# A change to a kernel

A Trainium2 kernel in Tile. Each change is traced through the code before it is run; then its result is given, and at the end why.

## The inputs

From the reference program:

~~~python
kernel_name = 'mk_sandwich_d1_jaxref_r4_b2c2d7'
_drawn_inputs = setup_inputs
def setup_inputs(seed: int=0):
    np.random.seed(seed)
    _w = jnp.asarray
    def _L0_attn_setup():
        import jax, jax.numpy as jnp
        import numpy as np
        import math
        B, T, D = (4, 1024, 512)
        H = 16
        HD = D // H
        L = 64
        K_TOP = 4
        key = jax.random.key(seed)
        ks = jax.random.split(key, 10)
        lim = 1.0 / math.sqrt(D)
        u = lambda k, shape: jax.random.uniform(k, shape, jnp.float32, -lim, lim)
        return {'hidden_states': jax.random.normal(ks[0], (B, T, D), jnp.float32), 'Wq': u(ks[1], (D, D)), 'bq': u(ks[2], (D,)), 'Wk': u(ks[3], (D, D)), 'bk': u(ks[4], (D,)), 'Wv': u(ks[5], (D, D)), 'bv': u(ks[6], (D,)), 'Wo': u(ks[7], (D, D)), 'bo': u(ks[8], (D,)), 'latent_keys': jax.random.normal(ks[9], (L, D), jnp.float32) * 0.1}
    _L0_attn_in = _L0_attn_setup()
    def _L0_ffn_setup():
        import jax, jax.numpy as jnp
        import numpy as np
        D_MODEL = 512
        D_EXPERT = 2048
        EPS = 1e-08
        def ternary_quant(w):
            scale = jnp.mean(jnp.abs(w)) + EPS
            q = jnp.clip(jnp.round(w / scale), -1.0, 1.0) * scale
            return w + jax.lax.stop_gradient(q - w)
        key = jax.random.key(seed)
        k_x, k_up, k_gate, k_down = jax.random.split(key, 4)
        std_in = 1.0 / np.sqrt(D_MODEL)
        std_exp = 1.0 / np.sqrt(D_EXPERT)
        return {'x': jax.random.normal(k_x, (4, 512, D_MODEL), dtype=jnp.float32), 'W_up': jax.random.normal(k_up, (D_EXPERT, D_MODEL), dtype=jnp.float32) * std_in, 'W_gate': jax.random.normal(k_gate, (D_EXPERT, D_MODEL), dtype=jnp.float32) * std_in, 'W_down': jax.random.normal(k_down, (D_MODEL, D_EXPERT), dtype=jnp.float32) * std_exp}
    _L0_ffn_in = _L0_ffn_setup()
    _d = {'L0_attn_hidden_states': _L0_attn_in['hidden_states'], 'L0_attn_Wq': _L0_attn_in['Wq'], 'L0_attn_bq': _L0_attn_in['bq'], 'L0_attn_Wk': _L0_attn_in['Wk'], 'L0_attn_bk': _L0_attn_in['bk'], 'L0_attn_Wv': _L0_attn_in['Wv'], 'L0_attn_bv': _L0_attn_in['bv'], 'L0_attn_Wo': _L0_attn_in['Wo'], 'L0_attn_bo': _L0_attn_in['bo'], 'L0_attn_latent_keys': _L0_attn_in['latent_keys'], 'L0_ffn_W_up': _L0_ffn_in['W_up'], 'L0_ffn_W_gate': _L0_ffn_in['W_gate'], 'L0_ffn_W_down': _L0_ffn_in['W_down']}
    _x0 = _d['L0_attn_hidden_states']
    _d['L0_attn_hidden_states'] = jax.random.normal(jax.random.fold_in(jax.random.key(seed), 1), (2, 2048, 512), dtype=_x0.dtype)
    del _x0
    return _d
def setup_inputs(seed=0):
    import zlib
    import numpy as np
    out = dict(_drawn_inputs(seed))
    spreads = {}
    factors = {'L0_attn_bq': 3.303}
    for name, (base, spread) in spreads.items():
        noise = np.random.default_rng([zlib.crc32(name.encode()), seed]).standard_normal(out[name].shape)
        drawn = base * np.exp(spread * noise) if base else spread * noise
        out[name] = jnp.asarray(drawn.astype(out[name].dtype))
    for name, factor in factors.items():
        out[name] = (out[name] * factor).astype(out[name].dtype)
    return out
~~~

## The kernel

This version passes the check below.

~~~python
import math
import re
from contextlib import ExitStack
import concourse.bass as bass
import concourse.tile as tile
from concourse import mybir
from concourse.masks import make_identity
from concourse._compat import with_exitstack
F32 = mybir.dt.float32
F32R = mybir.dt.float32r
BF16 = mybir.dt.bfloat16
AF = mybir.ActivationFunctionType
ALU = mybir.AluOpType
AX = mybir.AxisListType
P = 128
H = 16
HD = 32
L = 64
K_TOP = 4
LN_EPS = 1e-5
QUANT_EPS = 1e-8
MAGIC = 1.5 * 2.0**23
PAD = -3.0e38
TAKEN = -3.2e38
FIRST_STEPS = """
ast0 ast1 ast2 ars0 ast3 aap1 ars1 aap0 atr1 aap2 atr0 acp1 aap3 atr2 acp0 atr3 acp2 acp3 q0 v1
qc0 bh bl nst1 nst2 l0 su0 nst0 q1 lc0 nst3 su1 m0 nrs lc1 su2 r0 su3 q2 qc1 nap2 e0 nap0 su5 nap1
nap3 m1 l1 qc2 su6 r1 q3 su7 lc2 lc3 m2 e1 ntr1 n1 qc3 ntr3 ncp1 v0 ncp3 m3 sg2 n0 sg4 sg5 r3 t0
ntr0 tc0 ob0 sg6 ob1 sg7 r2 t1 ob2 tc1 e3 y0 ncp0 n3 e2 l2 yc0 n2 o1_0 lc5 lc4 o0_0 sd1 m5 t3
sd2 t2 r5 o2_0 tc2 ob3 sd3 o3_0 tc3 m4 e5 y1 sd0 r4 l3 yc1 o2_1 lc7 sd8 m7 o1_1 e4 o0_1 sd9 n4
sd5 v2 n5 lc6 sd6 sd7 m6 sg1 t5 r6 sg0 t4 o3_1 tc4 v3 tc5 r7 e6 sd4 sg3 n6 y2 e7 totg yc2 t6 scg
o2_2 tc6 n7 rdg0 su4 o3_2 rdg2 sgg0 totu t7 scu o0_2 tc7 rdu2 sgg2 y3 rdg6 sgu2 ntr2 o1_2 rdg4
yc3 sgg6 o3_3 rdu6 o2_3 ncp2 ost3 sgu6 o1_3 ost2 ors3 nq0 sgg4 ost1 ors2 onm3 rdu0 oap3 onm2
oap2 oad3 ors1 sgu0 o0_3 rdu4 oad2 nqc0 totd nq1 sgu4 fst2 scd frs2 ost0 rdd0 onm1 fap2 oap1
fst3 ors0 ftr2 nqc1 oad1 fhi2 nq2 frs3 sgd0 onm0 flo2 rdd1 fap3 oap0 fst1 sgd1 oad0 frs1 fst0
ftr3 nqc2 fhi3 fap1 nq3 frs0 flo3 fap0 ftr0 nqc3 fhi0 ftr1 flo0 fhi1 flo1
"""
LAST_O = ((0, 3), (1, 3), (2, 3), (3, 3))
RAW_ORDER = (
    ("g", 0), ("g", 2), ("u", 2), ("g", 6), ("u", 6), ("g", 4), ("u", 0), ("u", 4), ("d", 0),
    ("d", 1), ("d", 2), ("u", 1), ("u", 3), ("u", 5), ("u", 7), ("g", 1), ("g", 3), ("g", 5),
    ("g", 7), ("d", 3), ("d", 4), ("d", 5),
)
@with_exitstack
def latent_attention_ternary_glu(
    ctx: ExitStack,
    tc: tile.TileContext,
    x_in: bass.AP,
    wqT: bass.AP,
    wvT: bass.AP,
    woT: bass.AP,
    bqv: bass.AP,
    bo: bass.AP,
    latk: bass.AP,
    latv: bass.AP,
    wuT: bass.AP,
    wgT: bass.AP,
    wdT: bass.AP,
    out: bass.AP,
):
    nc = tc.nc
    NT, D = x_in.shape
    E = wuT.shape[1]
    DC = D // P
    EC = E // P
    TB = 512
    TT = TB // P
    NB = NT // TB
    G = 2 * TT
    HP = P // 2
    wpool = ctx.enter_context(tc.tile_pool(name="weights", bufs=1))
    work = ctx.enter_context(tc.tile_pool(name="work", bufs=2))
    small = ctx.enter_context(tc.tile_pool(name="small", bufs=4))
    dram = ctx.enter_context(tc.tile_pool(name="dram", bufs=3, space=bass.MemoryType.DRAM))
    ps_at = ctx.enter_context(tc.tile_pool(name="ps_at", bufs=2, space=bass.MemoryType.PSUM))
    ps_up = ctx.enter_context(tc.tile_pool(name="ps_up", bufs=1, space=bass.MemoryType.PSUM))
    ps_acc = ctx.enter_context(tc.tile_pool(name="ps_acc", bufs=TT, space=bass.MemoryType.PSUM))
    ctx.enter_context(tc.manual_schedule())
    def at_psum(name):
        return ps_at.tile([P, 512], F32, tag="at", name=name)
    def acc_psum(name):
        return ps_acc.tile([P, D], F32, tag="acc", name=name)
    def transposed(which, b, name, dtype):
        return work.tile([P, DC, TB], dtype, tag=f"{which}{b % 2}", name=name, bufs=1)
    x_tiles = {}
    CH = E // 2
    halves = [(k, h) for k in range(DC) for h in range(2)]
    raw = {}
    late = []
    for q in range(DC):
        w = work.tile([P, D], F32, tag="xa", name=f"raw_d_6_{q}", bufs=TT)
        late.append(w)
    for n, i in RAW_ORDER:
        raw[n, i] = wpool.tile([P, CH], F32, tag="chunk", name=f"raw_{n}_{i}", bufs=6 * DC)
    for q in range(DC):
        raw["d", 6 + q] = late[q]
    count = {"u": 2 * DC, "g": 2 * DC, "d": 2 * DC + 2}
    def load_x(b):
        x_tiles[b] = []
        for t in range(TT):
            xt = work.tile([P, D], F32, tag="x", name=f"x_{b}_{t}", bufs=2 * TT)
            r = b * TB + t * P
            nc.sync.dma_start(out=xt, in_=x_in[r : r + P, :])
            x_tiles[b].append(xt)
    normed = {}
    def load_normed(b):
        for t in range(TT):
            xt = work.tile([P, D], F32, tag="xa", name=f"xa_{b}_{t}", bufs=TT)
            r = b * TB + t * P
            nc.sync.dma_start(out=xt, in_=x_in[r : r + P, :])
            normed[b, t] = xt
    def load_up(n, src):
        for i, (k, h) in enumerate(halves):
            nc.sync.dma_start(
                out=raw[n, i], in_=src[k * P : (k + 1) * P, h * CH : (h + 1) * CH]
            )
    load_x(0)
    wq = wpool.tile([P, DC, D], F32, name="wq")
    wv = wpool.tile([P, DC, D], F32, name="wv")
    wo = wpool.tile([P, DC, D], F32, name="wo")
    bqv_sb = wpool.tile([P, 2, DC], F32, name="bqv_sb")
    bo_sb = wpool.tile([P, D], F32, name="bo_sb")
    lk = wpool.tile([P, DC, 2 * L], F32, name="lk")
    lv = wpool.tile([P, H // 2, HP], F32, name="lv")
    nc.sync.dma_start(out=wq, in_=wqT.rearrange("(c p) n -> p c n", p=P))
    nc.sync.dma_start(out=lk, in_=latk)
    nc.sync.dma_start(out=bqv_sb, in_=bqv)
    nc.sync.dma_start(out=wv, in_=wvT.rearrange("(c p) n -> p c n", p=P))
    nc.sync.dma_start(out=lv, in_=latv)
    nc.sync.dma_start(out=bo_sb, in_=bo.to_broadcast([P, D]))
    load_x(1)
    load_up("u", wuT)
    load_up("g", wgT)
    nc.sync.dma_start(out=wo, in_=woT.rearrange("(c p) n -> p c n", p=P))
    for i in range(count["d"]):
        rows = 2 * P if i < 6 else P
        r = i * 2 * P if i < 6 else 12 * P + (i - 6) * P
        nc.sync.dma_start(
            out=raw["d", i].rearrange("p (c n) -> p c n", n=D),
            in_=wdT[r : r + rows, :].rearrange("(c p) n -> p c n", p=P),
        )
    both = work.tile([P, 2, P], F32, tag="hid", name="ones", bufs=2)
    ones = both[:, 0, :]
    nc.vector.memset(ones, 1.0)
    for i in range(16):
        nc.tensor.matmul(at_psum(f"ones_{i}")[:, :P], lhsT=ones, rhs=ones, start=True, stop=True)
    ident = wpool.tile([P, P], F32, name="ident")
    make_identity(nc, ident)
    minus_half = wpool.tile([P, TT], F32, name="minus_half")
    nc.gpsimd.memset(minus_half, -0.5)
    columns = wpool.tile([P, 10], F32, name="columns")
    minus_magic = columns[:, 0:1]
    nc.gpsimd.memset(minus_magic, -MAGIC)
    tern = {}
    scales = {}
    inverses = {}
    sums = {n: wpool.tile([P, count[n]], F32, name=f"sums_{n}") for n in "ugd"}
    junk = work.tile([P, CH], BF16, tag="hid", name="junk", bufs=2)
    def sum_abs(n, i):
        w = raw[n, i]
        nc.scalar.activation(
            junk[:, : w.shape[-1]], w, AF.Abs, accum_out=sums[n][:, i : i + 1]
        )
    totals = {}
    def total(n):
        totals[n] = at_psum(f"tot_{n}")
        nc.tensor.matmul(
            totals[n][:, : count[n]], lhsT=ones, rhs=sums[n], start=True, stop=True
        )
    def scale(n):
        total = small.tile([P, 1], F32, tag="wtotal", name=f"total_{n}", bufs=1)
        nc.vector.tensor_reduce(total, totals[n][:, : count[n]], AX.X, ALU.add)
        sc = columns[:, 1 + "ugd".index(n) : 2 + "ugd".index(n)]
        nc.vector.tensor_scalar(sc, total, 1.0 / (D * E), QUANT_EPS, ALU.mult, ALU.add)
        scales[n] = sc
        inv = columns[:, 4 + "ugd".index(n) : 5 + "ugd".index(n)]
        nc.vector.reciprocal(inv, sc)
        inverses[n] = inv
    def rounded(n, i):
        w = raw[n, i]
        nc.gpsimd.tensor_scalar(w, w, inverses[n], MAGIC, ALU.mult, ALU.add)
    def sign(n, i):
        j = i if n != "d" or i < 6 else 6 + (i - 6) // 2
        if (n, j) not in tern:
            tern[n, j] = wpool.tile([P, CH], F32R, tag="chunk", name=f"tern_{n}_{j}", bufs=6 * DC)
        q = tern[n, j] if j == i and i < 6 or n != "d" else tern[n, j][:, (i % 2) * D : (i % 2 + 1) * D]
        nc.scalar.activation(q, raw[n, i], AF.Sign, bias=minus_magic)
    class Norm:
        def __init__(self, name):
            self.name = name
            self.mv = small.tile([P, TT, 2], F32, tag="mv", name=f"mv_{name}")
            self.rs = small.tile([P, TT], F32, tag="rs", name=f"rs_{name}")
            self.nm = None
        def stats(self, t, src):
            st = small.tile([P, 6], F32, tag="st", name=f"st_{self.name}_{t}")
            nc.vector.bn_stats(st, src)
            nc.vector.bn_aggr(self.mv[:, t, :], st)
        def rstd(self, lo, hi, scale=None):
            rs = self.rs[:, lo:hi]
            square = 1.0 if scale is None else scale[1]
            nc.gpsimd.tensor_scalar(rs, self.mv[:, lo:hi, 1], square, LN_EPS, ALU.mult, ALU.add)
            nc.gpsimd.tensor_tensor(rs, rs, minus_half[:, : hi - lo], ALU.pow)
            if scale is not None:
                nc.gpsimd.tensor_scalar(rs, rs, scale[0], 0.0, ALU.mult, ALU.add)
        def shift(self, t):
            if self.nm is None:
                self.nm = small.tile([P, TT], F32, tag="nm", name=f"nm_{self.name}", bufs=1)
            nc.vector.scalar_tensor_tensor(
                self.nm[:, t : t + 1], self.mv[:, t, 0:1], -1.0, self.rs[:, t : t + 1],
                ALU.mult, ALU.mult,
            )
        def apply_scalar(self, dst, src, t):
            nc.scalar.activation(
                dst, src, AF.Identity, bias=self.nm[:, t : t + 1], scale=self.rs[:, t : t + 1]
            )
        def apply(self, dst, src, t):
            nc.vector.tensor_scalar(
                dst, src, self.mv[:, t, 0:1], self.rs[:, t : t + 1], ALU.subtract, ALU.mult
            )
    def row(name):
        return work.tile([P, D], F32, tag="row", name=name, bufs=4)
    def transpose_row(h, name):
        pt = at_psum(f"pt_{name}")
        for c in range(DC):
            nc.tensor.transpose(pt[:, c * P : (c + 1) * P], h[:, c * P : (c + 1) * P], ident)
        return pt.rearrange("p (c k) -> p c k", k=P)
    class Attention:
        def __init__(self, b):
            self.b = b
            self.hT = None
            self.attnT = None
            self.norm_a = Norm(f"a{b}")
            self.norm_o = Norm(f"o{b}")
            self.norm_f = Norm(f"f{b}")
            self.rows = {}
            self.qT, self.w, self.top, self.m8, self.left, self.wT, self.pv = ({} for _ in range(7))
            self.po = {}
        def a_stats(self, t):
            self.norm_a.stats(t, normed[self.b, t])
        def a_rstd(self, lo, hi):
            self.norm_a.rstd(lo, hi)
        def a_apply(self, t):
            self.norm_a.apply(normed[self.b, t], normed[self.b, t], t)
        def a_blocks(self, c):
            if c == 0:
                self.da = dram.tile([P, 4, DC, P], F32, tag="da", name=f"da_{self.b}", bufs=2)
            z = work.tile([P, 4, P], F32, tag="w", name=f"za_{self.b}_{c}", bufs=4)
            for t in range(TT):
                nc.vector.transpose(
                    z[:, :, 32 * t : 32 * t + 32],
                    normed[self.b, t][:, c * P : (c + 1) * P].rearrange("p (k j) -> p k j", j=32),
                )
            nc.sync.dma_start(out=self.da[:, :, c, :], in_=z)
        def a_load(self):
            self.hT = transposed("X", self.b, f"hT_{self.b}", F32)
            for k in range(4):
                nc.sync.dma_start(
                    out=self.hT[32 * k : 32 * k + 32, :, :],
                    in_=self.da.rearrange("(a j) k c e -> k j a (c e)", j=32)[k],
                )
        def taken(self, k):
            return self.hT.rearrange("p a (c e) -> p c a e", e=P)[:, k]
        def ordered(self, k):
            return self.hT.rearrange("p a (c t i) -> p c t a i", t=TT, i=32)[:, k]
        def q(self, c):
            nm = f"{self.b}_{c}"
            pq = at_psum(f"pq_{nm}")
            for k in range(DC):
                nc.tensor.matmul(
                    pq, lhsT=wq[:, k, c * P : (c + 1) * P], rhs=self.taken(k),
                    start=(k == 0), stop=(k == DC - 1),
                )
            self.qT[c] = work.tile([P, TB], F32, tag="qT", name=f"qT_{nm}", bufs=1)
            nc.scalar.activation(self.qT[c], pq, AF.Identity, bias=bqv_sb[:, 0, c : c + 1])
        def l(self, c):
            qT = self.qT.pop(c)
            pls = [at_psum(f"pl_{self.b}_{c}_{pr}") for pr in range(2)]
            for t in range(TT):
                for pr in range(2):
                    rows = slice(pr * HP, (pr + 1) * HP)
                    nc.tensor.matmul(
                        pls[pr][:, t * P : (t + 1) * P],
                        lhsT=qT[rows, t * P : (t + 1) * P], rhs=lk[rows, c, :],
                        start=True, stop=True, tile_position=(pr * HP, 0),
                    )
            for pr in range(2):
                i = 2 * c + pr
                self.w[i] = work.tile([P, G, L], F32, tag="w", name=f"w_{self.b}_{i}", bufs=4)
                nc.scalar.activation(
                    self.w[i], pls[pr].rearrange("p (g l) -> p g l", l=L), AF.Copy,
                    scale=1.0 / math.sqrt(HD),
                )
        def m(self, i):
            m8 = small.tile([P, G, 8], F32, tag="m8", name=f"m8_{self.b}_{i}", bufs=2)
            self.m8[i] = m8
            for g in range(G):
                nc.vector.max(m8[:, g, :], self.w[i][:, g, :])
            nc.vector.memset(m8[:, :, K_TOP:8], PAD)
        def r(self, i):
            w, m8 = self.w[i], self.m8.pop(i)
            left = work.tile([P, G, L], F32, tag="left", name=f"left_{self.b}_{i}", bufs=2)
            self.left[i] = left
            for g in range(G):
                nc.vector.match_replace(left[:, g, :], m8[:, g, :], w[:, g, :], TAKEN)
            best = m8[:, :, 0:1]
            nc.vector.tensor_tensor(w, w, best.to_broadcast([P, G, L]), ALU.subtract)
            self.top[i] = small.tile([P, G, K_TOP], F32, tag="top", name=f"top_{self.b}_{i}", bufs=2)
            nc.vector.tensor_tensor(
                self.top[i], m8[:, :, 0:K_TOP], best.to_broadcast([P, G, K_TOP]), ALU.subtract
            )
        def e(self, i):
            nc.scalar.activation(self.top[i], self.top[i], AF.Exp)
            nc.scalar.activation(self.w[i], self.w[i], AF.Exp)
        def n(self, i):
            w = self.w[i]
            ri = small.tile([P, G], F32, tag="ri", name=f"ri_{self.b}_{i}", bufs=2)
            nc.vector.tensor_reduce(ri, self.top.pop(i), AX.X, ALU.add)
            nc.vector.reciprocal(ri, ri)
            nc.vector.scalar_tensor_tensor(
                w, self.left.pop(i), TAKEN, w, ALU.is_equal, ALU.mult
            )
            nc.vector.tensor_tensor(
                w, w, ri.rearrange("p (g o) -> p g o", o=1).to_broadcast([P, G, L]), ALU.mult
            )
        def z(self, i):
            z = work.tile([P, 4, P], F32, tag="left", name=f"z_{self.b}_{i}", bufs=2)
            nc.vector.transpose(
                z.rearrange("p k (t i) -> p t k i", i=32),
                self.w.pop(i).rearrange("p (t h) (b j) -> p t (h b) j", h=2, j=32),
            )
            dz = dram.tile([P, 4, P], F32, tag="dz", name=f"dz_{self.b}_{i}")
            nc.sync.dma_start(out=dz, in_=z)
            self.wT[i] = work.tile([P, TB], F32, tag="wT", name=f"wT_{self.b}_{i}", bufs=2)
            for k in range(4):
                nc.sync.dma_start(
                    out=self.wT[i][32 * k : 32 * k + 32, :].rearrange("j (a e) -> j a e", a=4),
                    in_=dz.rearrange("(a j) k e -> k j a e", j=32)[k],
                )
        def v(self, c, psum=at_psum):
            if self.attnT is None:
                self.attnT = transposed("Y", self.b, f"attnT_{self.b}", F32)
            self.pv[c] = psum(f"pv_{self.b}_{c}")
            for k in range(DC):
                nc.tensor.matmul(
                    self.pv[c], lhsT=wv[:, k, c * P : (c + 1) * P], rhs=self.ordered(k),
                    start=(k == 0), stop=False,
                )
        def y(self, c):
            self.y_pe(c)
            nc.scalar.activation(
                *self.sorted(self.attnT[:, c, :], self.pv.pop(c)), AF.Identity,
                bias=bqv_sb[:, 1, c : c + 1],
            )
        def sorted(self, dst, src):
            return dst, src
        def y_pe(self, c):
            for pr in range(2):
                nc.tensor.matmul(
                    self.pv[c][pr * HP : (pr + 1) * HP, :], lhsT=lv[:, 2 * c + pr, :],
                    rhs=self.wT.pop(2 * c + pr), start=False, stop=True,
                    tile_position=(0, pr * HP),
                )
        def o(self, t, chunks=range(DC), psum=at_psum):
            if t not in self.po:
                self.po[t] = psum(f"po_{self.b}_{t}")
            for c in chunks:
                nc.tensor.matmul(
                    self.po[t], lhsT=self.attnT[:, c, t * P : (t + 1) * P], rhs=wo[:, c, :],
                    start=(c == 0), stop=(c == DC - 1),
                )
        def o_bias(self, t):
            o = self.rows["o", t] = row(f"o_{self.b}_{t}")
            nc.vector.tensor_tensor(o, self.po.pop(t), bo_sb, ALU.add)
            self.norm_o.stats(t, o)
        def o_rstd(self, lo, hi):
            self.norm_o.rstd(lo, hi)
        def o_apply(self, t, engine=nc.gpsimd):
            o = self.rows.pop(("o", t))
            self.norm_o.apply(o, o, t)
            engine.tensor_tensor(x_tiles[self.b][t], x_tiles[self.b][t], o, ALU.add)
        def f_stats(self, t):
            self.norm_f.stats(t, x_tiles[self.b][t])
        def f_rstd(self, lo, hi):
            self.norm_f.rstd(lo, hi)
        def f_apply(self, t):
            self.rows["f", t] = row(f"h_f{self.b}_{t}")
            self.norm_f.apply(self.rows["f", t], x_tiles[self.b][t], t)
        def f_alloc(self):
            self.hi = transposed("X", self.b, f"hT_f{self.b}", F32R)
            self.lo = transposed("Y", self.b, f"lT_f{self.b}", F32R)
        def f_trans(self, t):
            src = transpose_row(self.rows.pop(("f", t)), f"f{self.b}_{t}")
            dst = self.hi[:, :, t * P : (t + 1) * P]
            nc.scalar.copy(dst, src)
            nc.vector.tensor_tensor(
                self.lo[:, :, t * P : (t + 1) * P], src, dst.bitcast(F32), ALU.subtract
            )
    class SecondAttention(Attention):
        def mixed(self, x):
            return x.rearrange("p (t a i) -> p a t i", t=TT, i=32)
        def taken(self, k):
            return self.hT[:, k, :]
        def ordered(self, k):
            return self.mixed(self.hT[:, k, :])
        def sorted(self, dst, src):
            return self.mixed(dst), src.rearrange("p (a t i) -> p a t i", t=TT, i=32)
        def a_apply(self, t):
            self.rows["a", t] = row(f"h_a{self.b}_{t}")
            self.norm_a.apply(self.rows["a", t], normed[self.b, t], t)
        def a_trans(self, t):
            if self.hT is None:
                self.hT = transposed("X", self.b, f"hT_{self.b}", F32)
            src = transpose_row(self.rows.pop(("a", t)), f"a{self.b}_{t}")
            nc.scalar.copy(self.hT[:, :, t * P : (t + 1) * P], src)
    class FirstAttention(SecondAttention):
        def a_stats(self, t):
            self.norm_a.stats(t, x_tiles[self.b][t])
        def a_apply(self, t):
            self.rows["a", t] = row(f"h_a{self.b}_{t}")
            self.norm_a.apply(self.rows["a", t], x_tiles[self.b][t], t)
        def a_trans_pe(self, t):
            if self.hT is None:
                self.hT = transposed("X", self.b, f"hT_{self.b}", F32)
            self.pt = getattr(self, "pt", {})
            self.pt[t] = transpose_row(self.rows.pop(("a", t)), f"a{self.b}_{t}")
        def a_copy(self, t):
            nc.scalar.copy(self.hT[:, :, t * P : (t + 1) * P], self.pt.pop(t))
        def q_pe(self, c, psum):
            self.pq = getattr(self, "pq", {})
            self.pq[c] = psum(f"pq_{self.b}_{c}")
            for k in range(DC):
                nc.tensor.matmul(
                    self.pq[c], lhsT=wq[:, k, c * P : (c + 1) * P], rhs=self.hT[:, k, :],
                    start=(k == 0), stop=(k == DC - 1),
                )
        def q_copy(self, c, qT):
            self.qT[c] = qT
            nc.scalar.activation(qT, self.pq.pop(c), AF.Identity, bias=bqv_sb[:, 0, c : c + 1])
        def l_pe(self, c):
            qT = self.qT.pop(c)
            self.pl = getattr(self, "pl", {})
            for pr in range(2):
                self.pl[2 * c + pr] = at_psum(f"pl_{self.b}_{c}_{pr}")
            for t in range(TT):
                for pr in range(2):
                    rows = slice(pr * HP, (pr + 1) * HP)
                    nc.tensor.matmul(
                        self.pl[2 * c + pr][:, t * P : (t + 1) * P],
                        lhsT=qT[rows, t * P : (t + 1) * P], rhs=lk[rows, c, :],
                        start=True, stop=True, tile_position=(pr * HP, 0),
                    )
        def l_copy(self, i):
            self.w[i] = work.tile([P, G, L], F32, tag="w", name=f"w_{self.b}_{i}", bufs=4)
            nc.scalar.activation(
                self.w[i], self.pl.pop(i).rearrange("p (g l) -> p g l", l=L), AF.Copy,
                scale=1.0 / math.sqrt(HD),
            )
        def v_pe(self, c):
            if self.attnT is None:
                self.attnT = transposed("Y", self.b, f"attnT_{self.b}", F32)
            self.pv[c] = ps_up.tile([P, TB], F32, tag="ug"[len(made["v"]) % 2], name=f"pv_0_{c}")
            made["v"].append(c)
            for k in range(DC):
                nc.tensor.matmul(
                    self.pv[c], lhsT=wv[:, k, c * P : (c + 1) * P], rhs=self.hT[:, k, :],
                    start=(k == 0), stop=False,
                )
        def t_pe(self, i):
            self.pw = getattr(self, "pw", {})
            w = self.w.pop(i)
            self.pw[i] = at_psum(f"pw_{self.b}_{i}")
            for t in range(TT):
                nc.tensor.transpose(
                    self.pw[i][:, t * P : (t + 1) * P], w[:, 2 * t : 2 * t + 2, :], ident
                )
        def t_copy(self, i):
            self.wT[i] = work.tile([P, TB], F32, tag="wT", name=f"wT_{self.b}_{i}", bufs=2)
            nc.scalar.copy(self.wT[i], self.pw.pop(i))
        def y_copy(self, c):
            nc.scalar.activation(
                self.attnT[:, c, :], self.pv.pop(c), AF.Identity, bias=bqv_sb[:, 1, c : c + 1]
            )
        def b_high(self):
            nc.scalar.copy(both[:, 1, :].bitcast(F32R), ones)
            self.bias = work.tile([P, D], F32R, tag="qT", name="bias", bufs=1)
            nc.scalar.copy(self.bias, bo_sb)
        def b_low(self):
            low = row("bias_low")
            nc.vector.tensor_tensor(low, bo_sb, self.bias.bitcast(F32), ALU.subtract)
            nc.vector.tensor_scalar(low, low, ident[:, 1:2], 0.0, ALU.mult, ALU.add)
            nc.vector.scalar_tensor_tensor(
                self.bias, self.bias.bitcast(F32), ident[:, 0:1], low, ALU.mult, ALU.add
            )
        def o_begin(self, t):
            self.po[t] = acc_psum(f"po_0_{t}")
            nc.tensor.matmul(
                self.po[t], lhsT=both[:, 1, :].bitcast(F32R), rhs=self.bias,
                start=True, stop=False,
            )
        def o_pe(self, t, c):
            nc.tensor.matmul(
                self.po[t], lhsT=self.attnT[:, c, t * P : (t + 1) * P], rhs=wo[:, c, :],
                start=False, stop=(t, c) in LAST_O,
            )
        def o_stats(self, t):
            self.norm_o.stats(t, self.po[t])
        def o_apply_first(self, t):
            self.rows["o", t] = row(f"o_0_{t}")
            self.norm_o.apply_scalar(self.rows["o", t], self.po.pop(t), t)
        def o_add(self, t):
            nc.vector.tensor_tensor(x_tiles[self.b][t], x_tiles[self.b][t], self.rows.pop(("o", t)), ALU.add)
        def f_trans_pe(self, t):
            self.pt[t] = transpose_row(self.rows.pop(("f", t)), f"f{self.b}_{t}")
        def f_high(self, t):
            if not hasattr(self, "hi"):
                self.hi = transposed("X", self.b, f"hT_f{self.b}", F32R)
            nc.scalar.copy(self.hi[:, :, t * P : (t + 1) * P], self.pt[t])
        def f_low(self, t):
            if not hasattr(self, "lo"):
                self.lo = transposed("Y", self.b, f"lT_f{self.b}", F32R)
            part = slice(t * P, (t + 1) * P)
            nc.vector.tensor_tensor(
                self.lo[:, :, part], self.pt.pop(t), self.hi[:, :, part].bitcast(F32),
                ALU.subtract,
            )
    class Experts:
        def __init__(self, b, parts):
            self.b = b
            self.parts = parts
            self.pu, self.pg, self.h, self.hid = {}, {}, {}, {}
            self.norm = Norm(f"y{b}")
        def up(self, n, e):
            p = ps_up.tile([P, TB], F32, tag=n, name=f"p{n}_{self.b}_{e}")
            for k in range(DC):
                for i, part in enumerate(self.parts):
                    nc.tensor.matmul(
                        p, lhsT=tern[n, 2 * k + e // 8][:, (e % 8) * P : (e % 8 + 1) * P], rhs=part[:, k, :],
                        start=(k == 0 and i == 0), stop=(k == DC - 1 and i == 1),
                    )
            (self.pu if n == "u" else self.pg)[e] = p
        def tanh(self, e):
            self.h[e] = work.tile([P, TB], F32, tag="hid", name=f"h_{self.b}_{e}", bufs=2)
            nc.scalar.activation(self.h[e], self.pu[e], AF.Tanh, scale=half_u[0])
        def silu(self, e):
            nc.vector.scalar_tensor_tensor(
                self.h[e], self.h[e], 1.0, self.pu.pop(e), ALU.add, ALU.mult
            )
        def gate(self, e):
            nc.vector.tensor_tensor(self.h[e], self.h[e], self.pg.pop(e), ALU.mult)
        def part(self, which, e):
            if self.b == NB - 1 and e == EC - 1:
                return work.tile([P, TB], F32R, tag="w", name=f"{which}_{self.b}_{e}", bufs=4)
            return work.tile([P, TB], F32R, tag=f"hid_{which}", name=f"{which}_{self.b}_{e}", bufs=2)
        def high(self, e):
            hi = self.part("hi", e)
            nc.scalar.copy(hi, self.h[e])
            self.hid[e] = [hi]
        def low(self, e):
            lo = self.part("lo", e)
            nc.vector.tensor_tensor(lo, self.h.pop(e), self.hid[e][0].bitcast(F32), ALU.subtract)
            self.hid[e].append(lo)
        def down(self, e, tiles=range(TT), last=True):
            if e == 0:
                self.acc = [acc_psum(f"acc_{self.b}_{t}") for t in range(TT)]
            wd = tern["d", e // 2][:, (e % 2) * D : (e % 2 + 1) * D]
            hid = self.hid.pop(e) if last else self.hid[e]
            for t in tiles:
                for i, part in enumerate(hid):
                    nc.tensor.matmul(
                        self.acc[t], lhsT=part[:, t * P : (t + 1) * P], rhs=wd,
                        start=(e == 0 and i == 0), stop=(e == EC - 1 and i == 1),
                    )
        def y_stats(self, t):
            self.norm.stats(t, self.acc[t])
        def y_rstd(self, lo, hi):
            self.norm.rstd(lo, hi, out_scale)
        def z_stats(self, t):
            rs = self.norm.rs[:, t : t + 1]
            self.norm.stats(t, self.acc[t])
            nc.vector.tensor_scalar(
                rs, self.norm.mv[:, t, 1:2], out_scale[1], LN_EPS, ALU.mult, ALU.add
            )
            nc.gpsimd.tensor_tensor(rs, rs, minus_half[:, 0:1], ALU.pow)
        def z_scale(self, t):
            rs = self.norm.rs[:, t : t + 1]
            nm = self.norm.mv[:, t, 0:1]
            nc.vector.tensor_scalar(rs, rs, out_scale[0], 0.0, ALU.mult, ALU.add)
            nc.vector.scalar_tensor_tensor(nm, nm, -1.0, rs, ALU.mult, ALU.mult)
            self.y = getattr(self, "y", {})
            self.y[t] = row(f"y_{self.b}_{t}")
        def z_apply(self, t, n=1, i=0):
            part = slice(i * D // n, (i + 1) * D // n)
            nc.scalar.activation(
                self.y[t][:, part], self.acc[t][:, part], AF.Identity,
                bias=self.norm.mv[:, t, 0:1], scale=self.norm.rs[:, t : t + 1],
            )
        def z_out(self, t, n=1, i=0):
            part = slice(i * D // n, (i + 1) * D // n)
            x = x_tiles[self.b][t]
            nc.vector.tensor_tensor(x[:, part], x[:, part], self.y[t][:, part], ALU.add)
            r = self.b * TB + t * P
            nc.sync.dma_start(out=out[r : r + P, part], in_=x[:, part])
        def y_out(self, t, engine=nc.gpsimd):
            x = x_tiles[self.b][t]
            y = row(f"y_{self.b}_{t}")
            self.norm.apply(y, self.acc[t], t)
            engine.tensor_tensor(x, x, y, ALU.add)
            r = self.b * TB + t * P
            nc.sync.dma_start(out=out[r : r + P, :], in_=x)
    half_u = []
    out_scale = []
    A = FirstAttention(0)
    nxt = FirstAttention(1)
    made = {"v": []}
    def half_scale():
        scale("u")
        half = columns[:, 7:8]
        nc.vector.tensor_scalar_mul(half, scales["u"], 0.5)
        half_u.append(half)
    def scale_out():
        scale("d")
        first = columns[:, 8:9]
        square = columns[:, 9:10]
        nc.vector.tensor_scalar(first, half_u[0], scales["g"], scales["d"], ALU.mult, ALU.mult)
        nc.vector.tensor_tensor(square, first, first, ALU.mult)
        out_scale.extend((first, square))
    def query_place(c):
        if c < 3:
            if not hasattr(nxt, "early"):
                nxt.early = transposed("Y", 1, "qT_1", F32)
            return nxt.early[:, c, :]
        return work.tile([P, TB], F32, tag="qT", name=f"qT_1_{c}", bufs=1)
    def first_query_place(c):
        tag = ("hid_hi", "hid_lo")[c // 2]
        return work.tile([P, TB], F32, tag=tag, name=f"qT_0_{c}", bufs=2)
    STEPS = {
        "ast": A.a_stats,
        "ars": lambda j: A.a_rstd(2 * j, 2 * j + 2),
        "aap": A.a_apply,
        "atr": A.a_trans_pe,
        "acp": A.a_copy,
        "q": lambda c: A.q_pe(c, acc_psum),
        "qc": lambda c: A.q_copy(c, first_query_place(c)),
        "l": A.l_pe,
        "lc": A.l_copy,
        "m": A.m,
        "r": A.r,
        "e": A.e,
        "n": A.n,
        "v": A.v_pe,
        "t": A.t_pe,
        "tc": A.t_copy,
        "y": A.y_pe,
        "yc": A.y_copy,
        "bh": A.b_high,
        "bl": A.b_low,
        "ob": A.o_begin,
        "o": A.o_pe,
        "ost": A.o_stats,
        "ors": lambda t: A.o_rstd(t, t + 1),
        "onm": A.norm_o.shift,
        "oap": A.o_apply_first,
        "oad": A.o_add,
        "fst": A.f_stats,
        "frs": lambda t: A.f_rstd(t, t + 1),
        "fap": A.f_apply,
        "ftr": A.f_trans_pe,
        "fhi": A.f_high,
        "flo": A.f_low,
        "nst": nxt.a_stats,
        "nrs": lambda: nxt.a_rstd(0, TT),
        "nap": nxt.a_apply,
        "ntr": nxt.a_trans_pe,
        "ncp": nxt.a_copy,
        "nq": lambda c: nxt.q_pe(c, at_psum),
        "nqc": lambda c: nxt.q_copy(c, query_place(c)),
        "totu": lambda: total("u"),
        "totg": lambda: total("g"),
        "totd": lambda: total("d"),
        "scu": half_scale,
        "scg": lambda: scale("g"),
        "scd": scale_out,
    }
    for n in "ugd":
        STEPS["s" + n] = lambda i, n=n: sum_abs(n, i)
        STEPS["rd" + n] = lambda i, n=n: rounded(n, i)
        STEPS["sg" + n] = lambda i, n=n: sign(n, i)
    for step in FIRST_STEPS.split():
        name, numbers = re.fullmatch(r"([a-z]+)([0-9_]*)", step).groups()
        STEPS[name](*(int(v) for v in numbers.split("_") if v))
    REST = (
        [(1, "d", 2)] + [(2 + i // 2, "u", 2 * i + 1) for i in range(DC)]
        + [(4 + i // 2, "g", 2 * i + 1) for i in range(DC)]
        + [(6, "d", 3), (7, "d", 4), (8, "d", 5)]
        + [(9 + i // 2, "d", 6 + i) for i in range(DC)]
    )
    def rest(e, place):
        for chunk, n, i in REST:
            if chunk == e and place == "tanh":
                rounded(n, i)
            elif chunk == e and place == "high":
                sign(n, i)
    def pieces(A, after):
        at = {(e, k): [] for e in range(EC) for k in range(4)}
        def put(e, k, f, *args):
            at[e, k].append(lambda: f(*args))
        if A.b > 1:
            if A.b == 2:
                put(0, 0, A.a_apply, 0)
                put(0, 0, A.a_apply, 1)
                put(0, 1, A.a_trans, 0)
                put(0, 1, A.a_trans, 1)
                put(0, 1, A.a_apply, 2)
                put(0, 1, A.a_apply, 3)
                put(0, 2, A.a_trans, 2)
                put(0, 2, A.a_trans, 3)
            put(1, 0, A.q, 0)
            put(2, 0, A.q, 1)
            put(4, 0, A.q, 2)
            put(6, 0, A.q, 3)
        put(1, 1, A.l, 0)
        put(2, 2, A.l, 1)
        put(5, 0, A.l, 2)
        put(7, 0, A.l, 3)
        for i in range(8):
            put(2 + i, 0, A.m, i)
            put(2 + i, 2, A.r, i)
            put(3 + i, 3, A.e, i)
            put(3 + i, 1, A.n, i)
            put(3 + i, 1, A.z, i)
        for c in range(DC):
            put(5 + 2 * c, 1, A.v, c)
            put(5 + 2 * c, 1, A.y, c)
        if after is not None and after.b == 2:
            put(14, 2, after.a_stats, 0)
            put(14, 2, after.a_stats, 1)
            put(15, 1, after.a_stats, 2)
            put(15, 1, after.a_stats, 3)
            put(15, 1, after.a_rstd, 0, 4)
        elif after is not None:
            put(10, 2, after.a_stats, 0)
            put(10, 2, after.a_stats, 1)
            put(11, 0, after.a_stats, 2)
            put(11, 0, after.a_stats, 3)
            put(11, 0, after.a_rstd, 0, TT)
            for t in range(TT):
                put(11, 1, after.a_apply, t)
            for c in range(DC):
                put(11, 2, after.a_blocks, c)
            put(15, 2, after.a_load)
        put(11, 2, A.o, 0)
        put(11, 2, A.o, 1)
        put(11, 2, A.o_bias, 0)
        put(12, 0, A.o, 2)
        put(12, 0, A.o_bias, 1)
        put(12, 0, A.o_rstd, 0, 2)
        put(12, 1, A.o, 3)
        put(12, 1, A.o_bias, 2)
        put(12, 2, A.o_apply, 0)
        put(12, 2, A.o_apply, 1)
        put(12, 2, A.o_bias, 3)
        put(12, 2, A.o_rstd, 2, 4)
        put(13, 0, A.o_apply, 2)
        put(13, 0, A.o_apply, 3)
        put(13, 1, A.f_stats, 0)
        put(13, 1, A.f_stats, 1)
        put(13, 1, A.f_rstd, 0, 2)
        put(13, 2, A.f_stats, 2)
        put(13, 2, A.f_stats, 3)
        put(13, 2, A.f_rstd, 2, 4)
        put(14, 0, A.f_apply, 0)
        put(14, 0, A.f_apply, 1)
        put(14, 1, A.f_alloc)
        put(14, 1, A.f_trans, 0)
        put(14, 1, A.f_trans, 1)
        put(14, 1, A.f_apply, 2)
        put(14, 1, A.f_apply, 3)
        put(15, 0, A.f_trans, 2)
        put(15, 0, A.f_trans, 3)
        return at
    prev = None
    for b in range(NB):
        if b > 0:
            A, nxt = nxt, after
        after = None
        F = Experts(b, (A.hi, A.lo))
        at = {}
        for e in range(EC):
            if e == 4 and 0 < b < NB - 1:
                load_x(b + 1)
            if e == (12 if b == 0 else 6) and b + 2 < NB:
                load_normed(b + 2)
            if e == 4:
                after = (SecondAttention if b == 0 else Attention)(b + 2) if b + 2 < NB else None
                if b + 1 < NB:
                    later = pieces(nxt, after)
                    at.update({k: v for k, v in later.items() if k[0] >= 4})
            elif e == 0 and b + 1 < NB:
                at.update({k: v for k, v in pieces(nxt, None).items() if k[0] < 4})
            def do(k):
                for f in at.get((e, k), ()):
                    f()
            def first(place):
                if b == 0:
                    rest(e, place)
            F.up("u", e)
            do(3)
            F.tanh(e)
            first("tanh")
            do(0)
            F.silu(e)
            if e == 1 and prev is not None:
                for t in range(TT):
                    prev.y_out(t)
            F.up("g", e)
            do(1)
            F.gate(e)
            F.high(e)
            first("high")
            if b == NB - 1 and e >= EC - 2:
                pass
            elif e > 0:
                F.down(e - 1)
            elif prev is not None:
                prev.down(EC - 1)
            do(2)
            if e == 0 and prev is not None:
                for t in range(TT):
                    prev.y_stats(t)
                prev.y_rstd(0, TT)
            F.low(e)
        prev = F
    for t in range(2):
        for e in (EC - 3, EC - 2):
            F.down(e, [t], False)
    for t in range(2):
        F.down(EC - 1, [t], False)
    for t in range(2, TT):
        for e in (EC - 3, EC - 2, EC - 1):
            F.down(e, [t], t == TT - 1)
    F.z_stats(0)
    F.z_stats(1)
    F.z_scale(0)
    F.z_apply(0)
    F.z_stats(2)
    F.z_scale(1)
    F.z_apply(1)
    F.z_stats(3)
    F.z_scale(2)
    F.z_apply(2)
    F.z_out(0)
    F.z_scale(3)
    F.z_apply(3, 2, 0)
    F.z_apply(3, 2, 1)
    F.z_out(1)
    F.z_out(2)
    F.z_out(3, 2, 0)
    F.z_out(3, 2, 1)
def kernel(**inputs):
    import numpy as np
    import concourse.bacc as bacc
    from concourse.bass_utils import run_bass_kernel_spmd
    a = {k.removeprefix("L0_attn_").removeprefix("L0_ffn_"): np.asarray(v) for k, v in inputs.items()}
    x = a["hidden_states"]
    B, T, D = x.shape
    lat = a["latent_keys"].reshape(L, H, HD)
    latk = np.zeros((P, D // P, 2 * L), lat.dtype)
    latv = np.zeros((P, H // 2, 2 * HD), lat.dtype)
    for h in range(H):
        c, j = divmod(h, P // HD)
        i = h % 2
        latk[j * HD : (j + 1) * HD, c, i * L : (i + 1) * L] = lat[:, h, :].T
        latv[i * L : (i + 1) * L, h // 2, i * HD : (i + 1) * HD] = lat[:, h, :]
    arrays = {
        "x": x.reshape(B * T, D),
        "wqT": a["Wq"].T,
        "wvT": a["Wv"].T,
        "woT": a["Wo"].T,
        "bqv": np.stack([a["bq"].reshape(-1, P).T, a["bv"].reshape(-1, P).T], axis=1),
        "bo": a["bo"].reshape(1, D),
        "latk": latk,
        "latv": latv,
        "wuT": a["W_up"].T,
        "wgT": a["W_gate"].T,
        "wdT": a["W_down"].T,
    }
    arrays = {f"in_{k}": np.ascontiguousarray(v) for k, v in arrays.items()}
    nc = bacc.Bacc("TRN2", target_bir_lowering=False, num_devices=1, dynamic_dma_scratch_size=1024)
    args = [
        nc.dram_tensor(k, v.shape, mybir.dt.from_np(v.dtype), kind="ExternalInput").ap()
        for k, v in arrays.items()
    ]
    args.append(nc.dram_tensor("out_x", (B * T, D), F32, kind="ExternalOutput").ap())
    with tile.TileContext(nc) as tc:
        latent_attention_ternary_glu(tc, *args)
    r = run_bass_kernel_spmd(nc, [arrays], core_ids=[0])
    return r.results[0]["out_x"].reshape(B, T, D)
~~~

## The check

Each version is built for the chip and then run in the instruction-level simulator with its race detector on. The run must end, and the outputs must be finite and agree with the reference within bounds. A version can fail by a data race, a semaphore race, a deadlock, NaN or inf, wrong values, a read of memory that it has not written, or a refusal by the build. The simulator fills memory that was never written with NaN and refuses most reads of bytes that still belong to an earlier tile. Tile gives a tile its slot at its first write; tiles of one tag take their slots in the order in which the code first writes them, while other ready work may be reordered; a deadlock over slots is found when the kernel is built. The race detector takes semaphore waits and drains, with what follows from them, as order. Queue order serves between TensorE's matmuls and transposes, except in the row-tile case below; on another engine it does not order a compute instruction's write after an earlier compute instruction's read, whatever the distance. It also counts as data races, when nothing orders them, two engines on one PSUM bank and 32-partition quadrant, reads included; two matmuls from different row tiles of one tiling mode into one bank and quadrant; and two Pool instructions in which different Q7 cores both read or both write the same 16 partitions, the cores being counted from each operand's start partition. A wait on an engine's compute instruction covers its earlier compute instructions. Most reads of SBUF or PSUM bytes last written under another tensor's name are refused, padding included.

## Change 1, to the kernel above

~~~diff
--- before.py
+++ after.py
@@ -243,7 +243,7 @@
             self.norm_a.apply(normed[self.b, t], normed[self.b, t], t)
         def a_blocks(self, c):
             if c == 0:
-                self.da = dram.tile([P, 4, DC, P], F32, tag="da", name=f"da_{self.b}", bufs=2)
+                self.da = dram.tile([P, 4, DC, P], F32, tag="da", name=f"da_{self.b}", bufs=3)
             z = work.tile([P, 4, P], F32, tag="w", name=f"za_{self.b}_{c}", bufs=4)
             for t in range(TT):
                 nc.vector.transpose(
@@ -385,6 +385,42 @@
         def f_apply(self, t):
             self.rows["f", t] = row(f"h_f{self.b}_{t}")
             self.norm_f.apply(self.rows["f", t], x_tiles[self.b][t], t)
+        def f_blocks(self, c):
+            if c == 0:
+                self.df = dram.tile([P, 4, DC, P], F32, tag="da", name=f"df_{self.b}", bufs=3)
+            z = work.tile([P, 4, P], F32, tag="w", name=f"zf_{self.b}_{c}", bufs=4)
+            for t in range(TT):
+                nc.vector.transpose(
+                    z[:, :, 32 * t : 32 * t + 32],
+                    self.rows["f", t][:, c * P : (c + 1) * P].rearrange("p (k j) -> p k j", j=32),
+                )
+            nc.sync.dma_start(out=self.df[:, :, c, :], in_=z)
+        def f_load(self, half):
+            if half == 0:
+                self.hi = transposed("X", self.b, f"hT_f{self.b}", F32R)
+                self.lo = transposed("Y", self.b, f"lT_f{self.b}", F32R)
+            columns = slice(2 * half * P, (2 * half + 2) * P)
+            for k in range(4):
+                nc.sync.dma_start(
+                    out=self.lo[32 * k : 32 * k + 32, :, columns].bitcast(F32),
+                    in_=self.df.rearrange("(a j) k c e -> k j a (c e)", j=32)[k, :, :, columns],
+                )
+        def f_split(self, half):
+            columns = slice(2 * half * P, (2 * half + 2) * P)
+            hi, lo = self.hi[:, :, columns], self.lo[:, :, columns]
+            nc.scalar.copy(hi, lo.bitcast(F32))
+            nc.vector.tensor_tensor(lo, lo.bitcast(F32), hi.bitcast(F32), ALU.subtract)
+        def split(self):
+            return [x.rearrange("p a (c t i) -> p c t a i", t=TT, i=32) for x in (self.hi, self.lo)]
+    class SecondAttention(Attention):
+        def mixed(self, x):
+            return x.rearrange("p (t a i) -> p a t i", t=TT, i=32)
+        def taken(self, k):
+            return self.hT[:, k, :]
+        def ordered(self, k):
+            return self.mixed(self.hT[:, k, :])
+        def sorted(self, dst, src):
+            return self.mixed(dst), src.rearrange("p (a t i) -> p a t i", t=TT, i=32)
         def f_alloc(self):
             self.hi = transposed("X", self.b, f"hT_f{self.b}", F32R)
             self.lo = transposed("Y", self.b, f"lT_f{self.b}", F32R)
@@ -395,15 +431,8 @@
             nc.vector.tensor_tensor(
                 self.lo[:, :, t * P : (t + 1) * P], src, dst.bitcast(F32), ALU.subtract
             )
-    class SecondAttention(Attention):
-        def mixed(self, x):
-            return x.rearrange("p (t a i) -> p a t i", t=TT, i=32)
-        def taken(self, k):
-            return self.hT[:, k, :]
-        def ordered(self, k):
-            return self.mixed(self.hT[:, k, :])
-        def sorted(self, dst, src):
-            return self.mixed(dst), src.rearrange("p (a t i) -> p a t i", t=TT, i=32)
+        def split(self):
+            return self.hi, self.lo
         def a_apply(self, t):
             self.rows["a", t] = row(f"h_a{self.b}_{t}")
             self.norm_a.apply(self.rows["a", t], normed[self.b, t], t)
@@ -534,7 +563,7 @@
             for k in range(DC):
                 for i, part in enumerate(self.parts):
                     nc.tensor.matmul(
-                        p, lhsT=tern[n, 2 * k + e // 8][:, (e % 8) * P : (e % 8 + 1) * P], rhs=part[:, k, :],
+                        p, lhsT=tern[n, 2 * k + e // 8][:, (e % 8) * P : (e % 8 + 1) * P], rhs=part[:, k],
                         start=(k == 0 and i == 0), stop=(k == DC - 1 and i == 1),
                     )
             (self.pu if n == "u" else self.pg)[e] = p
@@ -714,23 +743,34 @@
                 put(0, 1, A.a_apply, 3)
                 put(0, 2, A.a_trans, 2)
                 put(0, 2, A.a_trans, 3)
+        s = 1 if A.b > 2 else 0
+        if A.b == 2:
             put(1, 0, A.q, 0)
             put(2, 0, A.q, 1)
             put(4, 0, A.q, 2)
             put(6, 0, A.q, 3)
-        put(1, 1, A.l, 0)
-        put(2, 2, A.l, 1)
-        put(5, 0, A.l, 2)
-        put(7, 0, A.l, 3)
+        elif A.b > 2:
+            put(0, 1, A.q, 0)
+            put(1, 0, A.q, 1)
+            put(2, 0, A.q, 2)
+            put(5, 0, A.q, 3)
+        if s:
+            put(0, 2, A.l, 0)
+            put(1, 2, A.l, 1)
+        else:
+            put(1, 1, A.l, 0)
+            put(2, 2, A.l, 1)
+        put(5 - s, 0, A.l, 2)
+        put(7 - s, 0, A.l, 3)
         for i in range(8):
-            put(2 + i, 0, A.m, i)
-            put(2 + i, 2, A.r, i)
-            put(3 + i, 3, A.e, i)
-            put(3 + i, 1, A.n, i)
-            put(3 + i, 1, A.z, i)
+            put(2 - s + i, 0, A.m, i)
+            put(2 - s + i, 2, A.r, i)
+            put(3 - s + i, 3, A.e, i)
+            put(3 - s + i, 1, A.n, i)
+            put(3 - s + i, 1, A.z, i)
         for c in range(DC):
-            put(5 + 2 * c, 1, A.v, c)
-            put(5 + 2 * c, 1, A.y, c)
+            put(5 - s + 2 * c, 1, A.v, c)
+            put(5 - s + 2 * c, 1, A.y, c)
         if after is not None and after.b == 2:
             put(14, 2, after.a_stats, 0)
             put(14, 2, after.a_stats, 1)
@@ -738,52 +778,64 @@
             put(15, 1, after.a_stats, 3)
             put(15, 1, after.a_rstd, 0, 4)
         elif after is not None:
-            put(10, 2, after.a_stats, 0)
-            put(10, 2, after.a_stats, 1)
-            put(11, 0, after.a_stats, 2)
-            put(11, 0, after.a_stats, 3)
-            put(11, 0, after.a_rstd, 0, TT)
+            put(10 - s, 2, after.a_stats, 0)
+            put(10 - s, 2, after.a_stats, 1)
+            put(11 - s, 0, after.a_stats, 2)
+            put(11 - s, 0, after.a_stats, 3)
+            put(11 - s, 0, after.a_rstd, 0, TT)
             for t in range(TT):
-                put(11, 1, after.a_apply, t)
+                put(11 - s, 1, after.a_apply, t)
             for c in range(DC):
-                put(11, 2, after.a_blocks, c)
+                put(11 - s, 2, after.a_blocks, c)
             put(15, 2, after.a_load)
-        put(11, 2, A.o, 0)
-        put(11, 2, A.o, 1)
-        put(11, 2, A.o_bias, 0)
-        put(12, 0, A.o, 2)
-        put(12, 0, A.o_bias, 1)
-        put(12, 0, A.o_rstd, 0, 2)
-        put(12, 1, A.o, 3)
-        put(12, 1, A.o_bias, 2)
-        put(12, 2, A.o_apply, 0)
-        put(12, 2, A.o_apply, 1)
-        put(12, 2, A.o_bias, 3)
-        put(12, 2, A.o_rstd, 2, 4)
-        put(13, 0, A.o_apply, 2)
-        put(13, 0, A.o_apply, 3)
-        put(13, 1, A.f_stats, 0)
-        put(13, 1, A.f_stats, 1)
-        put(13, 1, A.f_rstd, 0, 2)
-        put(13, 2, A.f_stats, 2)
-        put(13, 2, A.f_stats, 3)
-        put(13, 2, A.f_rstd, 2, 4)
-        put(14, 0, A.f_apply, 0)
-        put(14, 0, A.f_apply, 1)
-        put(14, 1, A.f_alloc)
-        put(14, 1, A.f_trans, 0)
-        put(14, 1, A.f_trans, 1)
-        put(14, 1, A.f_apply, 2)
-        put(14, 1, A.f_apply, 3)
-        put(15, 0, A.f_trans, 2)
-        put(15, 0, A.f_trans, 3)
+        put(11 - s, 2, A.o, 0)
+        put(11 - s, 2, A.o, 1)
+        put(11 - s, 2, A.o_bias, 0)
+        put(12 - s, 0, A.o, 2)
+        put(12 - s, 0, A.o_bias, 1)
+        put(12 - s, 0, A.o_rstd, 0, 2)
+        put(12 - s, 1, A.o, 3)
+        put(12 - s, 1, A.o_bias, 2)
+        put(12 - s, 2, A.o_apply, 0)
+        put(12 - s, 2, A.o_apply, 1)
+        put(12 - s, 2, A.o_bias, 3)
+        put(12 - s, 2, A.o_rstd, 2, 4)
+        put(13 - s, 0, A.o_apply, 2)
+        put(13 - s, 0, A.o_apply, 3)
+        put(13 - s, 1, A.f_stats, 0)
+        put(13 - s, 1, A.f_stats, 1)
+        put(13 - s, 1, A.f_rstd, 0, 2)
+        put(13 - s, 2, A.f_stats, 2)
+        put(13 - s, 2, A.f_stats, 3)
+        put(13 - s, 2, A.f_rstd, 2, 4)
+        put(14 - s, 0, A.f_apply, 0)
+        put(14 - s, 0, A.f_apply, 1)
+        if s:
+            put(13, 1, A.f_apply, 2)
+            put(13, 1, A.f_apply, 3)
+            put(13, 2, A.f_blocks, 0)
+            put(13, 2, A.f_blocks, 1)
+            put(13, 2, A.f_load, 0)
+            put(14, 0, A.f_blocks, 2)
+            put(14, 0, A.f_blocks, 3)
+            put(14, 0, A.f_load, 1)
+            put(15, 0, A.f_split, 0)
+            put(15, 1, A.f_split, 1)
+        else:
+            put(14, 1, A.f_alloc)
+            put(14, 1, A.f_trans, 0)
+            put(14, 1, A.f_trans, 1)
+            put(14, 1, A.f_apply, 2)
+            put(14, 1, A.f_apply, 3)
+            put(15, 0, A.f_trans, 2)
+            put(15, 0, A.f_trans, 3)
         return at
     prev = None
     for b in range(NB):
         if b > 0:
             A, nxt = nxt, after
         after = None
-        F = Experts(b, (A.hi, A.lo))
+        F = Experts(b, A.split())
         at = {}
         for e in range(EC):
             if e == 4 and 0 < b < NB - 1:
~~~

### Trace

1. The hunks, in order.
 - `a_blocks`: DRAM tag "da" goes from bufs=2 to bufs=3.
 - New `Attention.f_blocks` writes "w" tiles and `df` (tag "da"). `f_load` DMAs into `lo` (tag Y). `f_split` writes `hi` (tag X) and rewrites `lo`. `split` gives views.
 - `SecondAttention` moves up and keeps `f_alloc`, `f_trans` and a plain `split`.
 - `Experts.up` reads `part[:, k]`.
 - `pieces`: `s = 1` for A.b > 2, new places for q, most of the rest one e earlier, and f_blocks/f_load/f_split replace the PE transposes.
 - `Experts(b, A.split())`.

2. Which class meets which method? NT = 4096 and TB = 512, so NB = 8. Blocks 0 and 1 are `FirstAttention`, 2 is `SecondAttention`, 3 to 7 are `Attention`. `f_alloc` is put only for s = 0 (A.b of 1 or 2), and both of those classes inherit it. `split` exists in all. `FirstAttention(0)` sets hi and lo in `f_high`/`f_low` before `A.split()`. Closed.

3. Layout. `nc.vector.transpose` works on 32x32 blocks, so z[32a+j, k, 32t+i] = f_t[32a+i, 128c+32k+j]. `df` holds that at [32a+j, k, c, 32t+i]. `f_load` puts it at lo[32k+j, a, 128c+32t+i]. The view `"p a (c t i) -> p c t a i"` at chunk c gives partition 32k+j and token 128t+32a+i, in natural order. The partition is the feature inside chunk c, matching `tern[n, 2 * k + e // 8]`. The last trip, c = 3, lands in columns 384:512. Values agree.

4. Halves. `f_load(0)` takes columns 0:256, that is c = 0 and 1, whose `f_blocks` stand before it at (13,2). `f_load(1)` takes 256:512, after blocks 2 and 3 at (14,0). Four k trips cover partitions 0 to 127. Is anything of `hi` or `lo` unwritten when `up` reads? `f_split(0)` and `f_split(1)` cover all four a and both column halves. Closed.

5. `f_split` operands: ACT reads SBUF lo as F32 and writes hi as F32R. DVE then writes lo in place, with two SBUF inputs both starting at partition 0, so no cross-quadrant pair arises. Reading and writing the same element at the same pattern is elementwise-safe. The DMA is F32 to F32 through the bitcast, so no cast occurs; the Trainium skill limits casts to the GpSimd queue, and this one is on SP. Does the matmul see an unrounded F32R operand? The last writer of every `lo` byte is the DVE with an F32R output. A build check that looked at an earlier overlapping F32 writer cannot be excluded from the printed lines.

6. Moving operand: `part[:, k]` has free dims t (step 128/4 = 32), a (step 512), i (step 1), 512 elements in all. `ordered(k)` already yields this shape for `v`, in F32. Dim 0 steps one partition, which is the only form the Trainium skill's SBUF page allows. The output is 512 fp32, one bank.

7. Order inside one e is do(3), do(0), do(1), do(2). For s = 1: q0 (0,1), l0 (0,2), q1 (1,0), l1 (1,2), q2 (2,0), l2 (4,0), q3 (5,0), l3 (6,0). Tag "qT" has bufs=1, and each l(c) comes before q(c+1). Its source hT was loaded at (15,2) of the block before. First m(0) is at (1,0) after l0; m(2) is at (3,0) after l1; m(4) is at (5,0) after l2; m(6) is at (7,0) after l3. r(i) is (1+i,2), e(i) (2+i,3), n and z (2+i,1). All in order, and the cut at e = 4 uses the same s on both sides.

8. "w" has 4 slots. l0 and l1 fill them. l2 at (4,0) needs z0 (2,1) and z1 (3,1); l3 at (6,0) needs z2 (4,1) and z3 (5,1). z7 is at (9,1), then four za at (10,2), two zf at (13,2) and two at (14,0), each waiting only on an earlier tile's DMA. l0 of the next block then waits on za/zf DMAs already issued. No cycle.

9. "wT" has 2 slots: z(2) at (4,1) is written before v(0), y(0) at (4,1), which free wT_0. Could the slot wait close a cycle? y(0) needs wT_0 and wT_1, loaded at (2,1) and (3,1), and v(0) needs only hT and PSUM. The DMA of wT_2 waits, while PE work does not depend on it. The last case, z(6) at (8,1) against y(2) at (8,1), is alike. "left" keeps r(i), n(i), z(i) in the same relative order.

10. "row" has 4 slots. o rows: o_bias at (10,2), (11,0), (11,1), then o_apply 0 and 1 at (11,2), o_bias(3) after them, o_apply 2 and 3 at (12,0). f_apply 0,1 at (13,0) and 2,3 at (13,1) take four slots, all read by the last `f_blocks` at (14,0). No other row is written between; `y_out` comes at e = 1 of the next block. `f_blocks` does not pop `self.rows`, but `normed` is likewise never popped, and a release follows the accessors. Closed.

11. Tags X and Y. In Y{B%2}, `attnT` is last read by o(3) at (11,1), and lo is first written at (13,2). In X{B%2}, `hT` is last read by v(3) at (10,1), and hi is first written by `f_split(0)` at (15,0). The other parity: `after.a_load` at (15,2) overwrites the current block's hi, whose last read is `F.up("g", 15)`, written before do(1). The sync queue waits there only after `f_load(1)` at (14,0), so `f_split` at (15,0) is not behind it.

12. "da": da_{B+1} is live (10,2) to (15,2), and df_B (13,2) to (14,0). Two are live at once. The DRAM tile's write and reads are dependencies tracked by Tile, and the completion semaphore carries them.

13. PSUM "at", 2 banks: pq0 at (0,1) and the two pl at (0,2) are each copied out at once. po_0 and po_1 at (10,2) come after pv_3 at (10,1); o(2) at (11,0) follows o_bias(0), and o(3) at (11,1) follows o_bias(1). The removed f_trans only frees banks.

14. Inputs for the shifted work: `load_normed(b + 2)` at e = 6 precedes a_stats at (9,2); `load_x(b + 1)` at e = 4 precedes o_apply at (11,2). f_stats 0,1 at (12,1) follow o_apply; f_stats 2,3 and their rstd at (12,2) precede f_apply 2,3 at (13,1). Norm tags mv and rs have at most three live of four. No SBUF tag grows.

15. Weighing: no fault follows. The riskiest new access is the in-place F32R rewrite of `lo` after an F32 DMA; for the values it is closed by `nc.vector.tensor_tensor(lo, lo.bitcast(F32), hi.bitcast(F32), ALU.subtract)` as last writer. Next is the permuted view, closed by step 3. The forecast is a pass, with a small remainder on a builder check.

Verdict before the run: it passes the check (chance of passing: 87 in 100).

### Result

The version passed the check.

## Why change 1 passed

A near version was refused by the build:

~~~text
ValueError: only gpsimd can initiate dmas that cast (dtypes that differ, or float32r to float32r), but attempted to cast in_=AP(tensor=Tile(name='zf_3_0_4348', shape=VecI64([128, 4, 128]), dtype=dt.float32r, base_partition=0, manual_sbuf_range=None, manual_base_name=None, donated_from=None), offset=0, ap=[[512, 128], [128, 4], [1, 128]], const_val=None, runtime_checks=(), dep_tracking_offset=None) to out=AP(tensor=Tile(name='df_3_4347', shape=VecI64([128, 4, 4, 128]), dtype=dt.float32r, base_partition=0, manual_sbuf_range=None, manual_base_name=None, donated_from=None), offset=0, ap=[[2048, 128], [512, 4], [1, 128]], const_val=None, runtime_checks=(), dep_tracking_offset=None)
[cut]
~~~

From that version to this one:

~~~diff
--- before.py
+++ after.py
@@ -388,9 +388,9 @@
         def f_blocks(self, c):
             if c == 0:
-                self.df = dram.tile([P, 4, DC, P], F32R, tag="da", name=f"df_{self.b}", bufs=3)
-            z = work.tile([P, 4, P], F32R, tag="w", name=f"zf_{self.b}_{c}", bufs=4)
+                self.df = dram.tile([P, 4, DC, P], F32, tag="da", name=f"df_{self.b}", bufs=3)
+            z = work.tile([P, 4, P], F32, tag="w", name=f"zf_{self.b}_{c}", bufs=4)
             for t in range(TT):
                 nc.vector.transpose(
-                    z.bitcast(F32)[:, :, 32 * t : 32 * t + 32],
+                    z[:, :, 32 * t : 32 * t + 32],
                     self.rows["f", t][:, c * P : (c + 1) * P].rearrange("p (k j) -> p k j", j=32),
                 )
@@ -400,10 +400,9 @@
                 self.hi = transposed("X", self.b, f"hT_f{self.b}", F32R)
                 self.lo = transposed("Y", self.b, f"lT_f{self.b}", F32R)
-            part = slice(2 * half, 2 * half + 2)
             columns = slice(2 * half * P, (2 * half + 2) * P)
             for k in range(4):
                 nc.sync.dma_start(
-                    out=self.lo[32 * k : 32 * k + 32, :, columns].rearrange("j a (c e) -> j a c e", c=2),
-                    in_=self.df.rearrange("(a j) k c e -> k j a c e", j=32)[k, :, :, part],
+                    out=self.lo[32 * k : 32 * k + 32, :, columns].bitcast(F32),
+                    in_=self.df.rearrange("(a j) k c e -> k j a (c e)", j=32)[k, :, :, columns],
                 )
         def f_split(self, half):
~~~

The easiest place to break is the new DMA path feeding F32R tiles. The rule comes from the message and agrees with the Trainium skill's DMA page: only gpsimd may issue a DMA that casts, and float32r to float32r counts as a cast, since the source is read as float32.

The near version declared both `zf` and `df` F32R. Its first `nc.sync.dma_start(out=self.df[:, :, c, :], in_=z)`, zf_3_0 to df_3, was refused for that reason. This version makes both F32.

`lo` is declared F32R for the matmuls, so `f_load` writes `self.lo[32 * k : 32 * k + 32, :, columns].bitcast(F32)`. Without the bitcast, the same rule would refuse F32 into F32R. The build stopped before the near version's `f_load`, so that refusal is not run.

The bytes become F32R afterwards on compute engines: `nc.scalar.copy(hi, lo.bitcast(F32))`, then the DVE subtraction that rewrites `lo`. Both halves cover every column before `up` reads.

The layout holds too. Chunk c, token 128t+32a+i sits at lo[32k+j, a, 128c+32t+i], and `split` restores token order.

On a chip. No chip run of this version is shown, and a pass in the simulator leaves that open.

The trace in hindsight. The forecast was right. Step 5 decided it: "The DMA is F32 to F32 through the bitcast, so no cast occurs". It spoke of the `lo` load; the store to `df` is F32 on both sides as well.

Step 8 is false in "each waiting only on an earlier tile's DMA": the four za slots were held by w_4 to w_7, whose last reader is `nc.vector.transpose` in `z`, at (6,1) to (9,1). In blocks 3 to 6 zf waits on the za DMAs; block 7 has no za, so there zf too waits on those transposes. No cycle follows.

Step 2 is false in "both of those classes inherit it": `SecondAttention` defines `f_alloc`; only `FirstAttention` inherits it.

Step 5's doubt about an earlier overlapping F32 writer was a guess about the builder; the pass shows only that the build did not refuse this DMA from `df` into `lo`.

To carry over. When a change routes data for F32R matmuls from a DRAM tile such as `df` through non-gpsimd DMAs, check that both operands of every such DMA are seen as F32, and that a compute instruction afterwards writes every byte as F32R.
